# Macaron transformer block: routed experts, softcapped attention, routed experts again

A Trainium2 kernel in Tile, and a series of changes to it. Each change is traced through the code, then its result is given.

The kernel keeps all 4,096 tokens in `x` in SBUF, as 32 tiles of 128 in 8 groups, and runs a feed-forward pass, attention and a second feed-forward pass over them. In each pass `route` normalises a group, fills `xnT`, `gate`, `mask` and `xtab`, `slots` turns the masks into 128 token indices per expert, and `expert` gathers rows, multiplies and scatter-adds into `acc`. The generators `route`, `shared`, `expert` and `project` are cut at `yield`, and `Fill` issues pieces of `shared` between the others by a cost account. PE runs in program order throughout, and DVE, ACT and Pool do so during attention. Tile dependencies, pool slots (two each for the PSUM tags `big`, `mm` and `aux`) and the `finish` calls order the rest.

## The inputs

The reference program's inputs, by name, type and shape:

~~~text
L0_attn_X: float32 [16, 256, 256]
L0_attn_Wq: float32 [256, 512]
L0_attn_Wk: float32 [256, 256]
L0_attn_Wv: float32 [256, 256]
L0_attn_Wo: float32 [512, 256]
L0_ffn_w_norm: float32 [256]
L0_ffn_w_router: float32 [256, 32]
L0_ffn_w_gate: float32 [32, 256, 176]
L0_ffn_w_up: float32 [32, 256, 176]
L0_ffn_w_down: float32 [32, 176, 256]
L0_ffn_sw_gate: float32 [256, 704]
L0_ffn_sw_up: float32 [256, 704]
L0_ffn_sw_down: float32 [704, 256]
L0_ffn_w_shared_gate: float32 [256, 1]
~~~

## The kernel

This version passes the check below.

~~~python
from contextlib import ExitStack
import numpy as np
import concourse.bass as bass
import concourse.tile as tile
from concourse import mybir
from concourse._compat import with_exitstack
F32 = mybir.dt.float32
BF16 = mybir.dt.bfloat16
I32 = mybir.dt.int32
AF = mybir.ActivationFunctionType
ALU = mybir.AluOpType
AX = mybir.AxisListType
PSUM = bass.MemoryType.PSUM
DRAM = bass.MemoryType.DRAM
P = 128
NB, T, C = 16, 256, 256
NTOK = NB * T
NT = NTOK // P
GT = 4
NG = NT // GT
GW = GT * P
NH, NKV, HD = 16, 8, 32
E, TOPK, F = 32, 4, 176
FR = 64
FE = F - FR
FS = 704
FC = [(0, 128), (128, 128), (256, 128), (384, 128), (512, 128), (640, FR)]
CAP = 128
LN_EPS = 1e-5
RMS_EPS = 1e-6
SOFTCAP = 50.0
QK_SCALE = 256.0 ** -0.5
TINY = float(np.finfo(np.float32).tiny)
XW = C + E
ET = mybir.EngineType
ROUTE_FILL, SLOT_FILL, FIRST_FILL, EXPERT_FILL, SUM_FILL, PROJECT_FILL = 2.0, 1.7, 6.0, 2.4, 17.0, 1.5
LAST_FILL = 8.0
MASK_FILL, ROW_FILL = 4.0, 3.2
WARM = (9, 3)
AHEAD = 3
LOGIT_FILL = 2.5
SPARE = (1.0, 0.0, 3.0, 4.0)
PROJECT_PIECES = ((2, 1), (0, 2), (2, 1), (0, 0))
_COLS = {}
_n = 0
for _name, _w in [("ident", P), ("cos", T), ("sin", T), ("iota", CAP),
                  ("ustrict", P), ("last", 1), ("block", P // NT), ("slot", 1), ("spare", 1), ("base", 1)]:
    _COLS[_name] = (_n, _w)
    _n += _w
NCONST = _n
def _constants():
    k = np.zeros((P, NCONST), np.float32)
    def put(name, value):
        o, w = _COLS[name]
        k[: value.shape[0], o : o + w] = value
    put("ident", np.eye(P))
    inv = (1.0 / np.float32(10000.0) ** (np.arange(0, HD, 2).astype(np.float32) / np.float32(HD))).astype(np.float32)
    freqs = np.arange(T, dtype=np.float32)[:, None] * inv[None, :]
    emb = np.concatenate([freqs, freqs], -1)
    put("cos", np.tile(np.cos(emb).T, (P // HD, 1)))
    sign = np.where(np.arange(HD) < HD // 2, -1.0, 1.0)
    put("sin", np.tile(np.sin(emb).T * sign[:, None], (P // HD, 1)))
    put("iota", np.tile(np.arange(CAP) + 0.5, (P, 1)))
    p = np.arange(P)[:, None]
    blocks = np.kron(np.eye(P // NT), np.ones((NT, NT)))
    put("ustrict", blocks * np.triu(np.ones((P, P)), 1))
    put("last", p % NT == NT - 1)
    put("block", p // NT == np.arange(P // NT))
    put("slot", p + 0.5)
    put("spare", p + NTOK - P)
    put("base", p % NT * P)
    return k
@with_exitstack
def macaron_kernel(ctx: ExitStack, tc: tile.TileContext, X, Wq, Wk, Wv, Wo, w_norm, w_router, w_gate, w_up,
                   w_down, sw_gate, sw_up, sw_down, w_shared_gate, consts, out):
    nc = tc.nc
    xf = X.rearrange("b t c -> (b t) c")
    of = out.rearrange("b t c -> (b t) c")
    ctx.enter_context(tc.manual_schedule(engines={ET.PE}))
    cpool = ctx.enter_context(tc.tile_pool(name="consts", bufs=1))
    dram = ctx.enter_context(tc.tile_pool(name="dram", bufs=1, space=DRAM))
    stat = ctx.enter_context(tc.tile_pool(name="stat", bufs=3))
    rows = ctx.enter_context(tc.tile_pool(name="rows", bufs=2))
    big = ctx.enter_context(tc.tile_pool(name="big", bufs=2, space=PSUM))
    ps1 = ctx.enter_context(tc.tile_pool(name="ps1", bufs=2, space=PSUM))
    kc = cpool.tile([P, NCONST], F32, name="kc")
    x = cpool.tile([P, NT, C], F32, name="x")
    def load_x(g, parts=1):
        for i in range(g * GT, (g + 1) * GT, GT // parts):
            j = i + GT // parts
            nc.sync.dma_start(x[:, i:j, :], xf[i * P : j * P, :].rearrange("(t p) c -> p t c", p=P))
    load_x(0, 2)
    nc.sync.dma_start(kc[:, 0:P], consts[:, 0:P])
    def const(name, parts=P):
        o, w = _COLS[name]
        return kc[:parts, o : o + w]
    ident = const("ident")
    cosb = const("cos").unsqueeze(1).to_broadcast([P, 2, T])
    sinb = const("sin").unsqueeze(1).to_broadcast([P, 2, T])
    slot = const("slot")
    zero = cpool.tile([P, XW], F32, name="zero")
    nc.gpsimd.memset(zero, 0.0)
    power = cpool.tile([P, GT], F32, name="power")
    nc.gpsimd.memset(power, -0.5)
    wnorm = cpool.tile([P, 2], F32, name="wnorm")
    nc.sync.dma_start(wnorm, w_norm.rearrange("(c p) -> p c", p=P))
    wr = cpool.tile([P, 1, 2, E], F32, name="wr")
    nc.sync.dma_start(wr[:, 0], w_router.rearrange("(c p) e -> p c e", p=P))
    sw = cpool.tile([P, 2, 2 * FS], F32, name="sw")
    swv = [w.rearrange("(c p) f -> p c f", p=P) for w in (sw_gate, sw_up)]
    f0 = FC[-1][0]
    for s in range(2):
        nc.sync.dma_start(sw[:, :, s * f0 : (s + 1) * f0], swv[s][:, :, 0:f0])
        nc.sync.dma_start(sw[:, :, 2 * f0 + s * FR : 2 * f0 + (s + 1) * FR], swv[s][:, :, f0:FS])
    wg = cpool.tile([P, C], F32, name="wg")
    nc.sync.dma_start(wg, w_shared_gate.rearrange("c e -> e c").to_broadcast([P, C]))
    nc.sync.dma_start(x[:, NT - 1, :], w_norm.unsqueeze(0).to_broadcast([P, C]))
    nc.vector.tensor_mul(wg, wg, x[:, NT - 1, :])
    load_x(1)
    swd = cpool.tile([P, len(FC), C], F32, name="swd")
    nc.sync.dma_start(swd[:, 0:5, :], sw_down[0:640, :].rearrange("(c p) d -> p c d", p=P))
    nc.gpsimd.memset(swd[FR:P, 5, :], 0.0)
    nc.sync.dma_start(swd[0:FR, 5, :], sw_down[640:FS, :])
    for g in range(2, NG):
        load_x(g)
    nc.sync.dma_start(kc[:, P:], consts[:, P:])
    triu = cpool.tile([P, P], BF16, name="triu")
    nc.vector.tensor_single_scalar(triu, const("iota"), slot, ALU.is_ge)
    wq = cpool.tile([P, 2, 2, 2, P], F32, name="wq")
    wk = cpool.tile([P, 2, C], F32, name="wk")
    wv = cpool.tile([P, 2, C], F32, name="wv")
    wo = cpool.tile([P, 2, 2, C], F32, name="wo")
    def load_attention():
        for c in range(2):
            for m in range(2):
                for s in range(2):
                    tc.keep_in_program_order(nc.sync.dma_start(
                        wq[:, c, m, s].rearrange("p (i d) -> p i d", d=HD),
                        Wq[c * P : (c + 1) * P, m * 256 : (m + 1) * 256]
                        .rearrange("p (i s d) -> p s i d", s=2, d=HD)[:, s],
                    ))
        for w, given in ((wk, Wk), (wv, Wv)):
            tc.keep_in_program_order(nc.sync.dma_start(w, given.rearrange("(c p) d -> p c d", p=P)))
        for m in range(2):
            for i in range(4):
                tc.keep_in_program_order(nc.sync.dma_start(
                    wo[HD * i : HD * (i + 1), m],
                    Wo.rearrange("(m i s d) c -> m i d s c", m=2, i=4, s=2)[m, i],
                ))
    ones = cpool.tile([P, HD], F32, name="ones")
    nc.gpsimd.memset(ones, 1.0)
    def warm(count):
        pw = ps1.tile([P, C], F32, tag="aux", name="pw")
        for _ in range(count):
            nc.tensor.matmul(pw, lhsT=zero[:, 0:P], rhs=zero[:, 0:C], start=True, stop=True)
    warm(WARM[0])
    xnT = cpool.tile([P, 2, NTOK], F32, name="xnT")
    mask = cpool.tile([P, E, NT], BF16, name="mask")
    gate = cpool.tile([P, NT], F32, name="gate")
    xtab, acc = [], []
    for n in range(2):
        xt_ = dram.tile([NTOK + CAP, XW], F32, name=f"xtab{n}")
        nc.sync.dma_start(xt_[NTOK:, :], zero)
        xtab.append(xt_)
        acc.append(dram.tile([NTOK + CAP, C], F32, name=f"acc{n}"))
    def clear(n):
        r = (NTOK + CAP) // P
        tc.keep_in_program_order(
            nc.sync.dma_start(
                acc[n].rearrange("(p r) d -> p r d", r=r), zero[:, 0:C].unsqueeze(1).to_broadcast([P, r, C])
            )
        )
    def moments(g):
        mv = stat.tile([P, GT, 2], F32, name="mv", bufs=5)
        for t in range(GT):
            st = stat.tile([P, 6], F32, name="st")
            nc.vector.bn_stats(st, x[:, g * GT + t, :])
            nc.vector.bn_aggr(mv[:, t, :], st)
        return mv
    def root(name, mv, scale, add):
        s = stat.tile([P, GT], F32, name=name, bufs=5)
        nc.gpsimd.tensor_scalar(s, mv[:, :, 1], scale, add, ALU.mult, ALU.add)
        nc.gpsimd.tensor_tensor(s, s, power, ALU.pow)
        return s
    def route(n, g):
        mv = moments(g)
        s2 = root("s2", mv, 1.0 + RMS_EPS, RMS_EPS * LN_EPS)
        s1 = root("s1", mv, 1.0, LN_EPS)
        xa = stat.tile([P, GT], F32, name="xa", bufs=5)
        nc.gpsimd.tensor_scalar(xa, s1, 0.5, 1.0, ALU.mult, ALU.add)
        xb = stat.tile([P, GT], F32, name="xb", bufs=5)
        nc.gpsimd.tensor_mul(xb, s1, mv[:, :, 0])
        nc.gpsimd.tensor_scalar_mul(xb, xb, -0.5)
        yield 0.0
        xr = rows.tile([P, GT, XW], F32, name="xr")
        for t in range(GT):
            i = g * GT + t
            nc.vector.tensor_scalar(
                xr[:, t, 0:C], x[:, i, :], mv[:, t, 0:1], s2[:, t : t + 1], ALU.subtract, ALU.mult
            )
        yield 0.0
        for h in range(GT // 2):
            pt = ps1.tile([P, 2, 2, P], F32, tag="mm", name="pt")
            for j in range(2):
                t = 2 * h + j
                for c in range(2):
                    nc.tensor.transpose(pt[:, c, j, :], xr[:, t, c * P : (c + 1) * P], ident)
            i0 = (g * GT + 2 * h) * P
            for c in range(2):
                nc.scalar.activation(
                    xnT[:, c, i0 : i0 + 2 * P], pt[:, c].rearrange("p j t -> p (j t)"), AF.Identity,
                    scale=wnorm[:, c : c + 1],
                )
            yield 0.5
            if h == 0:
                for t in range(GT):
                    i = g * GT + t
                    nc.scalar.activation(
                        x[:, i, :], x[:, i, :], AF.Identity, bias=xb[:, t : t + 1], scale=xa[:, t : t + 1]
                    )
                yield 0.0
        plt = ps1.tile([P, 1, P], F32, tag="mm", name="plt")
        for s in range(1):
            for c in range(2):
                for t in range(GT):
                    i = g * GT + t
                    nc.tensor.matmul(
                        plt[E * t : E * (t + 1), s, :], lhsT=wr[:, s, c, :], rhs=xnT[:, c, i * P : (i + 1) * P],
                        start=(c == 0), stop=(c == 1),
                    )
        lt = stat.tile([P, 1, P], F32, name="lt", bufs=1)
        nc.scalar.copy(lt, plt)
        for t in range(GT):
            i = g * GT + t
            junk = stat.tile([P, C], BF16, name="junk", bufs=1)
            nc.vector.scalar_tensor_tensor(
                junk, xr[:, t, 0:C], 1.0, wg, ALU.mult, ALU.mult, accum_out=gate[:, i : i + 1]
            )
        yield 0.8
        pl = ps1.tile([P, 1, GT, E], F32, tag="mm", name="pl")
        for s in range(1):
            nc.tensor.transpose(pl[:, s].rearrange("p t e -> p (t e)"), lt[:, s, :], ident)
        mx = stat.tile([P, GT, 1], F32, name="mx")
        nc.vector.tensor_reduce(mx[:, :, 0], pl[:, 0], AX.X, ALU.max)
        ex = stat.tile([P, GT, E], F32, name="ex", bufs=2)
        nc.vector.tensor_sub(ex, pl[:, 0], mx.to_broadcast([P, GT, E]))
        yield 0.2
        nc.scalar.activation(ex, ex, AF.Exp)
        yield 0.0
        tot = stat.tile([P, GT, 1], F32, name="tot")
        nc.vector.tensor_reduce(tot[:, :, 0], ex, AX.X, ALU.add)
        nc.vector.reciprocal(tot, tot)
        pr = stat.tile([P, GT, E + 4], F32, name="pr", bufs=1)
        nc.vector.memset(pr[:, :, E : E + 4], -1.0)
        nc.vector.tensor_mul(ex, ex, tot.to_broadcast([P, GT, E]))
        nc.vector.scalar_tensor_tensor(pr[:, :, 0:E], ex, TINY, ex, ALU.is_ge, ALU.mult)
        nc.gpsimd.tensor_copy(xr[:, :, C:XW], pr[:, :, 0:E])
        nc.sync.dma_start(xtab[n][g * GW : (g + 1) * GW, :].rearrange("(t p) c -> p t c", p=P), xr)
        top = stat.tile([P, GT, 8], F32, name="top")
        hit = stat.tile([P, GT, E + 4], F32, name="hit", bufs=1)
        for t in range(GT):
            nc.vector.max(top[:, t, :], pr[:, t, 0:E])
        nc.vector.memset(top[:, :, TOPK:8], -1.0)
        for t in range(GT):
            nc.vector.match_replace(hit[:, t, :], top[:, t, :], pr[:, t, :], 2.0)
        nc.vector.tensor_single_scalar(
            mask[:, :, g * GT : (g + 1) * GT], hit[:, :, 0:E].rearrange("p t e -> p e t"), 1.5, ALU.is_gt
        )
        yield 0.0
    def slots(pool, idx, q):
        EG, NI = 8, P // NT
        NB_ = EG // NI
        iota = const("iota").unsqueeze(1).to_broadcast([P, NB_, CAP])
        block = [slice(NT * i, NT * (i + 1)) for i in range(NI)]
        pc = ps1.tile([P, NB_, P], F32, tag="mm", name="pc")
        for h in range(NB_):
            for i in range(NI):
                nc.tensor.matmul(
                    pc[block[i], h, :], lhsT=mask[:, q * EG + NI * h + i, :], rhs=triu, start=True, stop=True
                )
        cum = pool.tile([P, NB_, P + 1], F32, name="cum")
        nc.scalar.copy(cum[:, :, 0:P], pc)
        nc.vector.tensor_copy(cum[:, :, P : P + 1], const("base").unsqueeze(1).to_broadcast([P, NB_, 1]))
        cnt = pool.tile([P, NB_], F32, name="cnt")
        nc.vector.tensor_copy(cnt, cum[:, :, P - 1])
        yield 0.3
        px = ps1.tile([P, NB_], F32, tag="aux", name="px")
        nc.tensor.matmul(px, lhsT=const("ustrict"), rhs=cnt, start=True, stop=True)
        lo = pool.tile([P, NB_, 1], F32, name="lo")
        nc.vector.tensor_copy(lo[:, :, 0], px)
        hi = pool.tile([P, NB_, 1], F32, name="hi")
        nc.vector.tensor_add(hi[:, :, 0], lo[:, :, 0], cnt)
        hib = pool.tile([P, NB_, NI], F32, name="hib")
        nc.vector.tensor_mul(
            hib, hi.to_broadcast([P, NB_, NI]), const("block").unsqueeze(1).to_broadcast([P, NB_, NI])
        )
        yield 0.2
        pn = ps1.tile([P, EG], F32, tag="aux", name="pn")
        nc.tensor.matmul(
            pn, lhsT=const("last").to_broadcast([P, P]), rhs=hib.rearrange("p h i -> p (h i)"), start=True, stop=True
        )
        empty = pool.tile([P, EG], F32, name="empty")
        nc.vector.tensor_scalar(empty, pn, slot, const("spare"), ALU.is_le, ALU.mult)
        sel = pool.tile([P, NB_, CAP], F32, name="sel")
        nc.vector.tensor_tensor(sel, iota, lo.to_broadcast([P, NB_, CAP]), ALU.is_ge)
        past = pool.tile([P, NB_, CAP], F32, name="past")
        nc.vector.tensor_tensor(past, iota, hi.to_broadcast([P, NB_, CAP]), ALU.is_ge)
        nc.gpsimd.tensor_sub(sel, sel, past)
        nc.vector.tensor_add(cum[:, :, 0:P], cum[:, :, 0:P], lo.to_broadcast([P, NB_, P]))
        yield 0.2
        row = pool.tile([P, NB_, NI], F32, name="row")
        for i0 in range(0, NI, 2):
            pa = [ps1.tile([P, NB_, P + 1], F32, tag="aux", name="pa") for _ in range(2)]
            for h in range(NB_):
                for j in range(2):
                    r = block[i0 + j]
                    nc.tensor.matmul(pa[j][:, h, :], lhsT=sel[r, h, :], rhs=cum[r, h, :], start=True, stop=True)
            for j in range(2):
                at = row[:, :, i0 + j]
                le = pool.tile([P, NB_, P], F32, name="le")
                nc.vector.tensor_single_scalar(le, pa[j][:, :, 0:P], slot, ALU.is_le)
                nc.vector.tensor_reduce(at, le, AX.X, ALU.add)
                nc.vector.tensor_add(at, at, pa[j][:, :, P])
            if i0 + 2 == NI:
                nc.vector.tensor_add(idx[:, q * EG : (q + 1) * EG], row.rearrange("p h i -> p (h i)"), empty)
            yield 0.5
    def shared(pool, g, last):
        act = pool.tile([P, len(FC), GW], F32, name="act")
        cols = slice(g * GW, (g + 1) * GW)
        for k, (f0, fw) in enumerate(FC):
            if k == 3:
                sg = stat.tile([P, GT], F32, name="sg")
                nc.scalar.activation(sg, gate[:, g * GT : (g + 1) * GT], AF.Tanh, scale=0.5)
                nc.vector.tensor_scalar(sg, sg, 1.0, 0.125, ALU.add, ALU.mult)
            pg = big.tile([P, 2, GW], F32, tag="big", name="pg")
            if fw == P:
                at = [f0, FC[-1][0] + f0]
                b = pg[:, 1, :]
            else:
                at = [2 * f0]
                b = pg[fw : 2 * fw, 0, :]
            for s, w0 in enumerate(at):
                for c in range(2):
                    nc.tensor.matmul(
                        pg[:, s, :], lhsT=sw[:, c, w0 : w0 + P], rhs=xnT[:, c, cols], start=(c == 0), stop=(c == 1)
                    )
            si = act[:fw, k, :]
            nc.scalar.activation(act[:, k, :], pg[:, 0, :], AF.Tanh, scale=0.5)
            nc.vector.scalar_tensor_tensor(si, si, 1.0, pg[:fw, 0, :], ALU.add, ALU.mult)
            nc.vector.tensor_mul(si, si, b)
            yield 1.7 * len(at)
        for t in range(GT):
            i = g * GT + t
            po = ps1.tile([P, C], F32, tag="mm", name="po")
            for k in range(len(FC)):
                nc.tensor.matmul(
                    po, lhsT=act[:, k, t * P : (t + 1) * P], rhs=swd[:, k, :], start=(k == 0),
                    stop=(k == len(FC) - 1),
                )
            nc.vector.scalar_tensor_tensor(x[:, i, :], po, sg[:, t : t + 1], x[:, i, :], ALU.mult, ALU.add)
            last(i)
            yield 2.6
    def expert(pool, n, e, idx, wd):
        xg = pool.tile([P, XW], F32, name="xg", bufs=AHEAD + 3)
        nc.gpsimd.indirect_dma_start(
            out=xg, out_offset=None, in_=xtab[n],
            in_offset=bass.IndirectOffsetOnAxis(ap=idx[:, e : e + 1], axis=0),
            bounds_check=NTOK + CAP - 1, oob_is_err=True,
        )
        yield
        wgu = pool.tile([P, 2, 2 * F], F32, name="wgu", bufs=3)
        for s, w in enumerate((w_gate, w_up)):
            w = w[e].rearrange("(c p) f -> p c f", p=P)
            nc.sync.dma_start(wgu[:, :, s * FE : (s + 1) * FE], w[:, :, 0:FE])
            nc.sync.dma_start(wgu[:, :, 2 * FE + s * FR : 2 * FE + (s + 1) * FR], w[:, :, FE:F])
        nc.sync.dma_start(wd[:, 0], w_down[e, 0:FE, :])
        nc.sync.dma_start(wd[0:FR, 1], w_down[e, FE:F, :])
        pt = ps1.tile([P, 2, P], F32, tag="mm", name="pte")
        for c in range(2):
            nc.tensor.transpose(pt[:, c, :], xg[:, c * P : (c + 1) * P], ident)
        xgT = pool.tile([P, 2, P], F32, name="xgT", bufs=2)
        for c in range(2):
            nc.scalar.activation(xgT[:, c, :], pt[:, c, :], AF.Identity, scale=wnorm[:, c : c + 1])
        yield
        pg = ps1.tile([P, 3, P], F32, tag="aux", name="pge")
        for n_, w0, fw in ((0, 0, FE), (2, 2 * FE, 2 * FR), (1, FE, FE)):
            for c in range(2):
                nc.tensor.matmul(
                    pg[:fw, n_, :], lhsT=wgu[:, c, w0 : w0 + fw], rhs=xgT[:, c, :], start=(c == 0), stop=(c == 1)
                )
        si = pool.tile([FE, 2, P], F32, name="sie", bufs=2)
        a = pg[:FE].rearrange("p n t -> p t n")[:, :, 0:3:2].rearrange("p t n -> p n t")
        nc.scalar.activation(si, a, AF.Tanh, scale=0.5)
        nc.vector.scalar_tensor_tensor(si, si, 1.0, a, ALU.add, ALU.mult)
        nc.vector.tensor_mul(si[:, 0, :], si[:, 0, :], pg[:FE, 1])
        nc.vector.tensor_mul(si[:FR, 1, :], si[:FR, 1, :], pg[FR : 2 * FR, 2])
        yield
        po = ps1.tile([P, C], F32, tag="aux", name="poe")
        for k in range(2):
            nc.tensor.matmul(po, lhsT=si[:, k, :], rhs=wd[:, k, :], start=(k == 0), stop=(k == 1))
        y = pool.tile([P, C], F32, name="y", bufs=2)
        nc.vector.tensor_scalar(y, po, xg[:, C + e : C + e + 1], 0.25, ALU.mult, ALU.mult)
        nc.gpsimd.indirect_dma_start(
            out=acc[n], out_offset=bass.IndirectOffsetOnAxis(ap=idx[:, e : e + 1], axis=0),
            in_=y, in_offset=None, bounds_check=NTOK + CAP - 1, oob_is_err=True, compute_op=ALU.add,
        )
        yield
    def read_sums(pool, n, g, bufs):
        a = pool.tile([P, GT, C], F32, name="a", bufs=bufs)
        nc.sync.dma_start(a, acc[n][g * GW : (g + 1) * GW, :].rearrange("(t p) c -> p t c", p=P))
        return a
    def add_sums(g, a):
        nc.gpsimd.tensor_add(x[:, g * GT : (g + 1) * GT, :], x[:, g * GT : (g + 1) * GT, :], a)
    made = [[] for _ in range(NG)]
    def project(pool, g):
        a = read_sums(pool, 0, g, 1)
        yield 0.0
        add_sums(g, a)
        yield 0.0
        mv = moments(g)
        s1 = root("s1", mv, 1.0, LN_EPS)
        hb = stat.tile([P, GT], F32, name="hb")
        nc.gpsimd.tensor_mul(hb, s1, mv[:, :, 0])
        nc.gpsimd.tensor_scalar_mul(hb, hb, -1.0)
        yield 0.0
        for t in range(GT):
            nc.scalar.activation(
                a[:, t, :], x[:, g * GT + t, :], AF.Identity, bias=hb[:, t : t + 1], scale=s1[:, t : t + 1]
            )
        yield 0.0
        hT = pool.tile([P, 2, GW], F32, name="hT")
        for p in range(GT // 2):
            pt = ps1.tile([P, 2, 2, P], F32, tag="mm", name="pta")
            for j in range(2):
                t = 2 * p + j
                for c in range(2):
                    nc.tensor.transpose(pt[:, c, j, :], a[:, t, c * P : (c + 1) * P], ident)
            nc.scalar.copy(
                hT[:, :, 2 * p * P : 2 * (p + 1) * P].rearrange("p c (j t) -> p c j t", t=P), pt
            )
            yield 0.5
        def turned(dst, weights):
            pq = ps1.tile([P, GW], F32, tag="mm", name="pq")
            for c in range(2):
                nc.tensor.matmul(pq, lhsT=weights[:, c, :], rhs=hT[:, c, :], start=(c == 0), stop=(c == 1))
            qs = pool.tile([P, 2, T], F32, name="qs", bufs=2)
            nc.vector.stream_shuffle(
                qs.rearrange("p b t -> p (b t)"), pq, [(d + HD // 2) % HD for d in range(HD)]
            )
            dst = dst.rearrange("p (b t) -> p b t", t=T)
            nc.vector.tensor_mul(dst, pq.rearrange("p (b t) -> p b t", t=T), cosb)
            nc.gpsimd.tensor_mul(qs, qs, sinb)
            nc.gpsimd.tensor_add(dst, dst, qs)
        qT = pool.tile([P, 2, 2, GW], F32, name="qT", bufs=2)
        kT = pool.tile([P, 2, GW], F32, name="kT", bufs=2)
        made[g] += [qT, kT]
        for m in range(2):
            turned(kT[:, m, :], wk[:, :, m * P : (m + 1) * P])
            yield 1.75
            for s in range(2):
                turned(qT[:, m, s, :], wq[:, :, m, s, :])
                yield 1.75
            if m == 0:
                v = pool.tile([P, GT, NKV, HD], F32, name="v", bufs=2)
                made[g].append(v)
                for p in range(GT // 2):
                    pv = ps1.tile([P, 2, C], F32, tag="mm", name="pv")
                    for j in range(2):
                        t = 2 * p + j
                        for c in range(2):
                            nc.tensor.matmul(
                                pv[:, j, :], lhsT=hT[:, c, t * P : (t + 1) * P], rhs=wv[:, c, :], start=(c == 0),
                                stop=(c == 1),
                            )
                    nc.vector.tensor_copy(
                        v[:, 2 * p : 2 * (p + 1)].rearrange("p j h d -> p j (h d)"), pv
                    )
                    yield 1.75
    def scores(pool, u, qT, kT):
        _, b, m = u
        t0 = b * T
        made = []
        for k0, w in ((0, T), (P, P)):
            dst = pool.tile([P, 4, 2, w], F32, name=f"p{w}", bufs=2)
            sc = [big.tile([P, 2, 2 * T], F32, tag="big", name="sc") for _ in range(2)]
            for i in range(4):
                r = slice(HD * i, HD * (i + 1))
                nc.tensor.matmul(
                    sc[i // 2][:, i % 2, 0 : 2 * w].rearrange("p (s t) -> p s t", s=2),
                    lhsT=kT[r, m, t0 + k0 : t0 + k0 + P], rhs=qT[r, m, :, t0 + T - w : t0 + T],
                    start=True, stop=True,
                )
            parts = [dst[:, 2 * h : 2 * h + 2].rearrange("p j s t -> p j (s t)") for h in range(2)]
            for h in range(2):
                nc.scalar.activation(parts[h], sc[h][:, :, 0 : 2 * w], AF.Tanh, scale=QK_SCALE / SOFTCAP)
            for h in range(2):
                nc.scalar.activation(parts[h], parts[h], AF.Exp, scale=SOFTCAP)
                diag = dst[:, 2 * h : 2 * h + 2, :, 0:P].rearrange("p j s t -> p (j s) t")
                nc.gpsimd.affine_select(
                    out=diag, in_=diag, compare_op=ALU.is_ge, fill=0.0,
                    base=0, pattern=[[0, 4], [1, P]], channel_multiplier=-1,
                )
            made.append(dst)
            yield made
    def late_sums(pool, pa, pb):
        dst = pool.tile([P, 4, 2, P], F32, name="plate", bufs=1)
        nc.vector.tensor_add(dst, pa[:, :, :, P:T], pb)
        return dst
    def values(pool, u, v, pa, pb, pc, yT):
        _, b, m = u
        y = ps1.tile([P, 2, T], F32, tag="aux", name="y")
        den = ps1.tile([P, 2, T], F32, tag="aux", name="den")
        late = slice(P, T)
        va, vb = [[v[:, 2 * b + j, 4 * m + i, :] for i in range(4)] for j in range(2)]
        products = [
            (y, slice(0, T), va, pa, True, False),
            (y, late, vb, pb, False, True),
        ]
        if pc is None:
            products = [(den, slice(0, T), [ones] * 4, pa, True, False)] + products
            products += [(den, late, [ones] * 4, pb, False, True)]
        else:
            products = [(den, slice(0, P), [ones] * 4, pa[:, :, :, 0:P], True, True)] + products
            products += [(den, late, [ones] * 4, pc, True, True)]
        for dst, at, w, p, start, stop in products:
            for i in range(4):
                nc.tensor.matmul(dst[HD * i : HD * (i + 1), :, at], lhsT=w[i], rhs=p[:, i], start=start, stop=stop)
        dT = pool.tile([P, 2 * T // HD, HD], F32, name="dT")
        nc.vector.transpose(dT.rearrange("p n d -> p (n d)"), den.rearrange("p s t -> p (s t)"))
        rc = stat.tile([P, 2 * T // HD, 1], F32, name="rc")
        nc.vector.reciprocal(rc, dT[:, :, 0:1])
        rb = pool.tile([P, 2 * T // HD, HD], F32, name="rb")
        nc.vector.transpose(rb, rc.to_broadcast([P, 2 * T // HD, HD]))
        nc.vector.tensor_mul(
            yT[:, m].rearrange("p s t -> p (s t)"), y.rearrange("p s t -> p (s t)"),
            rb.rearrange("p n d -> p (n d)"),
        )
    def project_out(g, b, yT):
        for qh in range(2):
            t = g * GT + 2 * b + qh
            po = ps1.tile([P, C], F32, tag="mm", name="poa")
            for c in range(4):
                nc.tensor.matmul(
                    po, lhsT=yT[:, c // 2, c % 2, qh * P : (qh + 1) * P], rhs=wo[:, c // 2, c % 2, :],
                    start=(c == 0), stop=(c == 3),
                )
            nc.vector.tensor_add(x[:, t, :], po, x[:, t, :])
    def advance(work, count=1):
        for _ in range(count if work else 0):
            next(work, None)
    class Fill:
        def __init__(self, pool, last=lambda i: None):
            self.ready = 0
            self.done = 0
            self.left = 0.0
            self.works = [shared(pool, g, last) for g in range(NG)]
        def step(self):
            if self.done >= min(self.ready, NG):
                return None
            cost = next(self.works[self.done], None)
            if cost is None:
                self.done += 1
                return self.step()
            return cost
        def take(self, us):
            self.left += us
            while self.left > 0:
                cost = self.step()
                if cost is None:
                    self.left = 0.0
                    return
                self.left -= cost
        def finish(self, groups):
            while self.done < groups and self.step() is not None:
                pass
    def feed_forward(n, pool, works, fill):
        for g, work in works.items():
            later = [works.get(g + d) for d in range(3)]
            next(work)
            if g == 0:
                next(later[1])
            fill.take(ROUTE_FILL)
            advance(work, 2)
            advance(later[1])
            if n == 0 and g == 0:
                warm(WARM[1])
            fill.take(ROUTE_FILL)
            next(work)
            fill.ready = g + 1
            fill.take(LOGIT_FILL)
            advance(work, 2)
            advance(later[2])
            fill.take(ROUTE_FILL)
            next(work)
        if n == 0:
            clear(0)
            load_attention()
        idx = pool.tile([P, E], I32, name="idx")
        fill.take(MASK_FILL)
        with tc.tile_pool(name=f"slots{n}", bufs=4, side="right") as sp:
            works = [slots(sp, idx, q) for q in range(E // 8)]
            for step in range(5):
                for w in works:
                    next(w)
                    fill.take(SLOT_FILL if step < 3 else ROW_FILL)
        fill.take(FIRST_FILL)
        wds = [pool.tile([FE, 2, C], F32, name=f"wd{i}") for i in range(3)]
        for wd in wds:
            nc.gpsimd.memset(wd[FR:FE, 1, :], 0.0)
        steps = [expert(pool, n, e, idx, wds[e % 3]) for e in range(E)]
        for e in range(AHEAD):
            next(steps[e])
        with tc.manual_schedule(engines={ET.Pool}):
            for e in range(E + 2):
                if e + AHEAD < E:
                    next(steps[e + AHEAD])
                for late in range(3):
                    if 0 <= e - late < E:
                        next(steps[e - late], None)
                fill.take(EXPERT_FILL)
    sh = ctx.enter_context(tc.tile_pool(name="shared", bufs=1))
    fill = Fill(sh)
    proj = ExitStack()
    with tc.tile_pool(name="ffn0", bufs=1) as pool:
        first = {g: route(0, g) for g in range(NG)}
        advance(first[0], 2)
        feed_forward(0, pool, first, fill)
        clear(1)
        ordered = ExitStack()
        ordered.enter_context(tc.manual_schedule(engines={ET.DVE, ET.Activation, ET.Pool}))
        pp = proj.enter_context(tc.tile_pool(name="proj", bufs=1, side="right", reuse_waits="tile"))
        projects = {0: project(pp, 0)}
        next(projects[0])
        fill.take(SUM_FILL)
        advance(projects[0], 2)
        fill.take(FIRST_FILL)
        next(projects[0])
        fill.take(PROJECT_FILL)
        advance(projects[0], 2)
        fill.finish(2)
        projects[1] = project(pp, 1)
        for k in range(8):
            advance(projects[1], k in (0, 2, 4, 6))
            advance(projects[0])
            fill.take(PROJECT_FILL)
        advance(projects[1], 2)
        projects[2] = project(pp, 2)
        next(projects[2])
    def store(i, tiles=1):
        nc.sync.dma_start(
            of[i * P : (i + tiles) * P, :].rearrange("(t p) c -> p t c", p=P), x[:, i : i + tiles, :]
        )
    sums, late = {}, []
    def end(i, engine=nc.vector):
        if i // GT in sums:
            engine.tensor_add(x[:, i, :], x[:, i, :], sums[i // GT][:, i % GT, :])
            store(i)
        else:
            late.append(i)
    fill2 = Fill(sh, end)
    units = [(g, b, m) for g in range(NG) for b in range(2) for m in range(2)]
    with tc.tile_pool(name="attn", bufs=1, reuse_waits="tile") as pool:
        probs, outs, routing = {}, {}, {}
        def spare_time(us):
            (fill if fill.done < NG else fill2).take(us)
        for k in range(len(units) + 2):
            g, j = divmod(k, 4)
            u = units[k] if k < len(units) else None
            mine, ahead = projects.get(g + 1), projects.get(g + 2)
            def unit_values():
                if 1 <= k <= len(units):
                    d = units[k - 1]
                    if d[2] == 0:
                        outs[d[:2]] = pool.tile([P, 2, 2, T], F32, name="yT")
                    values(pool, d, made[d[0]][2], *probs.pop(d), outs[d[:2]])
            if 1 <= k <= len(units):
                d = units[k - 1]
                probs[d].append(late_sums(pool, *probs[d]) if d[0] < NG - 1 else None)
            if u:
                parts = scores(pool, u, *made[g][:2])
                next(parts)
            if k >= 2 and units[k - 2][2] == 1:
                d = units[k - 2][:2]
                project_out(*d, outs.pop(d))
            advance(mine, PROJECT_PIECES[j][0])
            if mine is None and j % 2 == 0:
                unit_values()
            if u:
                probs[u] = next(parts)
            if j == 0:
                advance(routing.get(g - 2))
            if j == 2:
                advance(routing.get(g - 2))
            if j == 3:
                advance(ahead)
            if mine is not None or j % 2:
                unit_values()
            if j == 3:
                advance(routing.get(g - 1))
            if j == 1:
                advance(routing.get(g - 2))
                if mine is None:
                    spare_time(LOGIT_FILL)
            spare_time(SPARE[j])
            if j == 3:
                advance(routing.get(g - 2))
            advance(mine, PROJECT_PIECES[j][1])
            if j == 1 and g >= 1:
                routing[g - 1] = route(1, g - 1)
                next(routing[g - 1])
                advance(routing.get(g - 2))
                fill2.ready = max(g - 1, 0)
            if j == 2:
                advance(routing.get(g - 1))
            if j == 0:
                advance(routing.get(g - 2))
            fill.finish(min(g + 3, NG))
            if j == 3:
                advance(ahead, 2)
            elif j < 2:
                advance(ahead)
            if j == 3 and g + 3 < NG:
                projects[g + 3] = project(pp, g + 3)
                next(projects[g + 3])
        advance(routing[NG - 2], 2)
        advance(routing[NG - 1])
        fill2.ready = NG - 1
        fill2.take(LAST_FILL)
        ordered.close()
    proj.close()
    with tc.tile_pool(name="ffn1", bufs=1, reuse_waits="tile") as pool:
        feed_forward(1, pool, {NG - 1: routing[NG - 1]}, fill2)
        begun = fill2.done
        with tc.tile_pool(name="sums", bufs=1, side="right", reuse_waits="tile") as sp:
            for g in range(NG):
                sums[g] = read_sums(sp, 1, g, NG)
            for g in range(begun):
                add_sums(g, sums[g])
                store(g * GT, GT)
            for i in late:
                if i // GT >= begun:
                    end(i, nc.gpsimd)
            fill2.finish(NG)
_INS = ["L0_attn_X", "L0_attn_Wq", "L0_attn_Wk", "L0_attn_Wv", "L0_attn_Wo", "L0_ffn_w_norm", "L0_ffn_w_router",
        "L0_ffn_w_gate", "L0_ffn_w_up", "L0_ffn_w_down", "L0_ffn_sw_gate", "L0_ffn_sw_up", "L0_ffn_sw_down",
        "L0_ffn_w_shared_gate"]
def kernel(**inputs):
    import concourse.bacc as bacc
    from concourse.bass_utils import run_bass_kernel_spmd
    nc = bacc.Bacc("TRN2", target_bir_lowering=False, num_devices=1)
    arrays, args = {}, []
    given = {name: np.ascontiguousarray(inputs[name]) for name in _INS}
    given["constants"] = _constants()
    for name, a in given.items():
        arrays[f"in_{name}"] = a
        args.append(nc.dram_tensor(f"in_{name}", a.shape, mybir.dt.from_np(a.dtype), kind="ExternalInput").ap())
    args.append(nc.dram_tensor("out_0", (NB, T, C), F32, kind="ExternalOutput").ap())
    with tile.TileContext(nc) as tc:
        macaron_kernel(tc, *args)
    return run_bass_kernel_spmd(nc, [arrays], core_ids=[0]).results[0]["out_0"]
~~~

## The check

Each version is built for the chip and then run in the instruction-level simulator with its race detector on. The run must end, and the outputs must be finite and agree with the reference within bounds. A version can fail by a data race (a PSUM bank conflict among them), a semaphore race, a deadlock, NaN or inf, wrong values, a read of memory that it has not written, or a refusal by the build. The simulator fills memory that was never written with NaN and refuses most reads of bytes that still belong to an earlier tile. Tile gives a tile its slot at its first write; tiles of one tag take their slots in the order in which the code first writes them, while other ready work may be reordered; a deadlock over slots is found when the kernel is built.

## Change 1, to the kernel above

~~~diff
--- before.py
+++ after.py
@@ -33,13 +33,14 @@
 TINY = float(np.finfo(np.float32).tiny)
 XW = C + E
 ET = mybir.EngineType
-ROUTE_FILL, SLOT_FILL, FIRST_FILL, EXPERT_FILL, SUM_FILL, PROJECT_FILL = 2.0, 1.7, 6.0, 2.4, 17.0, 1.5
+ROUTE_FILL, SLOT_FILL, FIRST_FILL, EXPERT_FILL, SUM_FILL, PROJECT_FILL = 2.0, 1.7, 6.0, 2.15, 17.0, 1.5
 LAST_FILL = 8.0
 MASK_FILL, ROW_FILL = 4.0, 3.2
 WARM = (9, 3)
 AHEAD = 3
 LOGIT_FILL = 2.5
 SPARE = (1.0, 0.0, 3.0, 4.0)
+LAST, BEFORE_LAST = 4 * (NG - 1), 5.0
 PROJECT_PIECES = ((2, 1), (0, 2), (2, 1), (0, 0))
 _COLS = {}
 _n = 0
@@ -182,7 +183,8 @@
         nc.gpsimd.tensor_scalar(s, mv[:, :, 1], scale, add, ALU.mult, ALU.add)
         nc.gpsimd.tensor_tensor(s, s, power, ALU.pow)
         return s
-    def route(n, g):
+    def route(n, g, rows):
+        bank = "mm" if n and g < NG - 1 else "aux"
         mv = moments(g)
         s2 = root("s2", mv, 1.0 + RMS_EPS, RMS_EPS * LN_EPS)
         s1 = root("s1", mv, 1.0, LN_EPS)
@@ -192,13 +194,19 @@
         nc.gpsimd.tensor_mul(xb, s1, mv[:, :, 0])
         nc.gpsimd.tensor_scalar_mul(xb, xb, -0.5)
         yield 0.0
-        xr = rows.tile([P, GT, XW], F32, name="xr")
+        xr = rows.tile([P, GT, XW], F32, name="xr", bufs=3 - n)
         for t in range(GT):
             i = g * GT + t
             nc.vector.tensor_scalar(
                 xr[:, t, 0:C], x[:, i, :], mv[:, t, 0:1], s2[:, t : t + 1], ALU.subtract, ALU.mult
             )
         yield 0.0
+        def mixed():
+            for t in range(GT):
+                i = g * GT + t
+                nc.scalar.activation(
+                    x[:, i, :], x[:, i, :], AF.Identity, bias=xb[:, t : t + 1], scale=xa[:, t : t + 1]
+                )
         for h in range(GT // 2):
             pt = ps1.tile([P, 2, 2, P], F32, tag="mm", name="pt")
             for j in range(2):
@@ -212,14 +220,10 @@
                     scale=wnorm[:, c : c + 1],
                 )
             yield 0.5
-            if h == 0:
-                for t in range(GT):
-                    i = g * GT + t
-                    nc.scalar.activation(
-                        x[:, i, :], x[:, i, :], AF.Identity, bias=xb[:, t : t + 1], scale=xa[:, t : t + 1]
-                    )
+            if h == 0 and n:
+                mixed()
                 yield 0.0
-        plt = ps1.tile([P, 1, P], F32, tag="mm", name="plt")
+        plt = ps1.tile([P, 1, P], F32, tag=bank, name="plt")
         for s in range(1):
             for c in range(2):
                 for t in range(GT):
@@ -237,7 +241,7 @@
                 junk, xr[:, t, 0:C], 1.0, wg, ALU.mult, ALU.mult, accum_out=gate[:, i : i + 1]
             )
         yield 0.8
-        pl = ps1.tile([P, 1, GT, E], F32, tag="mm", name="pl")
+        pl = ps1.tile([P, 1, GT, E], F32, tag=bank, name="pl")
         for s in range(1):
             nc.tensor.transpose(pl[:, s].rearrange("p t e -> p (t e)"), lt[:, s, :], ident)
         mx = stat.tile([P, GT, 1], F32, name="mx")
@@ -263,6 +267,8 @@
         nc.vector.memset(top[:, :, TOPK:8], -1.0)
         for t in range(GT):
             nc.vector.match_replace(hit[:, t, :], top[:, t, :], pr[:, t, :], 2.0)
+        if n == 0:
+            mixed()
         nc.vector.tensor_single_scalar(
             mask[:, :, g * GT : (g + 1) * GT], hit[:, :, 0:E].rearrange("p t e -> p e t"), 1.5, ALU.is_gt
         )
@@ -553,6 +559,7 @@
             self.ready = 0
             self.done = 0
             self.left = 0.0
+            self.steps = 0
             self.works = [shared(pool, g, last) for g in range(NG)]
         def step(self):
             if self.done >= min(self.ready, NG):
@@ -560,8 +567,13 @@
             cost = next(self.works[self.done], None)
             if cost is None:
                 self.done += 1
+                self.steps = 0
                 return self.step()
+            self.steps += 1
             return cost
+        def gates(self):
+            while self.steps % (len(FC) + GT) < len(FC) and self.step() is not None:
+                pass
         def take(self, us):
             self.left += us
             while self.left > 0:
@@ -580,7 +592,7 @@
             if g == 0:
                 next(later[1])
             fill.take(ROUTE_FILL)
-            advance(work, 2)
+            advance(work, 1 + n)
             advance(later[1])
             if n == 0 and g == 0:
                 warm(WARM[1])
@@ -622,7 +634,7 @@
     fill = Fill(sh)
     proj = ExitStack()
     with tc.tile_pool(name="ffn0", bufs=1) as pool:
-        first = {g: route(0, g) for g in range(NG)}
+        first = {g: route(0, g, pool) for g in range(NG)}
         advance(first[0], 2)
         feed_forward(0, pool, first, fill)
         clear(1)
@@ -683,6 +695,10 @@
                 d = units[k - 2][:2]
                 project_out(*d, outs.pop(d))
             advance(mine, PROJECT_PIECES[j][0])
+            if k == LAST:
+                fill2.step()
+            if j == 2:
+                advance(routing.get(g - 2))
             if mine is None and j % 2 == 0:
                 unit_values()
             if u:
@@ -699,16 +715,19 @@
                 advance(routing.get(g - 1))
             if j == 1:
                 advance(routing.get(g - 2))
-                if mine is None:
-                    spare_time(LOGIT_FILL)
-            spare_time(SPARE[j])
+            if k == LAST - 2:
+                fill2.gates()
+            elif LAST - 2 < k < LAST + 3:
+                if k != LAST + 1:
+                    fill2.step()
+            else:
+                spare_time(BEFORE_LAST if LAST - 4 <= k < LAST - 2 else SPARE[j])
             if j == 3:
                 advance(routing.get(g - 2))
             advance(mine, PROJECT_PIECES[j][1])
             if j == 1 and g >= 1:
-                routing[g - 1] = route(1, g - 1)
+                routing[g - 1] = route(1, g - 1, rows)
                 next(routing[g - 1])
-                advance(routing.get(g - 2))
                 fill2.ready = max(g - 1, 0)
             if j == 2:
                 advance(routing.get(g - 1))
~~~

The change parameterizes `route` by its `xr` pool, switches some `plt` and `pl` tags, delays first-pass mixing of `x`, and rearranges how attention advances `routing` and `fill2`. Two things are to be checked: whether first-pass `mixed` is issued before `shared` adds into the same tiles of `x`, and whether the advances of `routing[NG - 2]` carry it through its `xtab` and `mask` writes.

With `n == 0`, `mixed` sits in segment 8 of `route`, and `fill.ready = g + 1` follows segment 5. Only `LOGIT_FILL` and `ROUTE_FILL`, 4.5 of cost, lie between. `shared` charges 5 × 3.4 + 1.7 = 18.7 before it adds into `x`, and 29.1 per group against 8.5 taken per trip, so `mixed` is issued first.

`routing[6]` runs segments 1 to 3 at `k` 29 to 31, 4 and 5 at 32, 6 at 33, and the last `advance` adds 7 and 8. Segment 9, with the `xtab` and `mask` writes, is never issued: a second fault, of stale masks and unwritten rows rather than of space.

Pools are placed earlier, during the build. Bytes per partition held: `consts` 103,904, `stat` 5,056, `rows` 9,216, `shared` 12,288, and `ffn0` 27,776 plus three `xr` of 4,608, or 41,600. That is 172,064. The Trainium skill's page "SBUF — State Buffer" leaves about 208 KiB usable, 212,992, so about 40,928 remain. `proj` opens inside `ffn0` and asks 45,056, with `qT` alone 16,384. It cannot be placed.

Verdict: the build refuses it.

Result: the version was refused by the build.

~~~text
ValueError: Not enough space for pool "proj" with 44 kb per partition, max_allocated=0 in MemoryType.SB. There was 39.8125 kb per partition left
  Pool allocated at kernel.py:643
  line 778, in kernel: macaron_kernel(tc, *args)
~~~

## Change 2, to the kernel above

~~~diff
--- before.py
+++ after.py
@@ -250,14 +250,14 @@
         tot = stat.tile([P, GT, 1], F32, name="tot")
         nc.vector.tensor_reduce(tot[:, :, 0], ex, AX.X, ALU.add)
         nc.vector.reciprocal(tot, tot)
-        pr = stat.tile([P, GT, E + 4], F32, name="pr", bufs=1)
+        pr = stat.tile([P, GT, E + 4], F32, name="pr", bufs=2)
         nc.vector.memset(pr[:, :, E : E + 4], -1.0)
         nc.vector.tensor_mul(ex, ex, tot.to_broadcast([P, GT, E]))
         nc.vector.scalar_tensor_tensor(pr[:, :, 0:E], ex, TINY, ex, ALU.is_ge, ALU.mult)
         nc.gpsimd.tensor_copy(xr[:, :, C:XW], pr[:, :, 0:E])
         nc.sync.dma_start(xtab[n][g * GW : (g + 1) * GW, :].rearrange("(t p) c -> p t c", p=P), xr)
         top = stat.tile([P, GT, 8], F32, name="top")
-        hit = stat.tile([P, GT, E + 4], F32, name="hit", bufs=1)
+        hit = stat.tile([P, GT, E + 4], F32, name="hit", bufs=2)
         for t in range(GT):
             nc.vector.max(top[:, t, :], pr[:, t, 0:E])
         nc.vector.memset(top[:, :, TOPK:8], -1.0)
@@ -284,7 +284,7 @@
         cnt = pool.tile([P, NB_], F32, name="cnt")
         nc.vector.tensor_copy(cnt, cum[:, :, P - 1])
         yield 0.3
-        px = ps1.tile([P, NB_], F32, tag="aux", name="px")
+        px = ps1.tile([P, NB_], F32, tag="mm", name="px")
         nc.tensor.matmul(px, lhsT=const("ustrict"), rhs=cnt, start=True, stop=True)
         lo = pool.tile([P, NB_, 1], F32, name="lo")
         nc.vector.tensor_copy(lo[:, :, 0], px)
~~~

The change gives `pr` and `hit` two buffers each and moves `px` from tag `aux` to tag `mm`. Two things are to be checked: whether every byte of a `pr` slot that `match_replace` reads is written for that group, and whether `px` can always obtain an `mm` slot without waiting on work ordered after it.

`pr` is `[P, GT, E + 4]`. In every group the `memset` writes columns 32 to 35 and `scalar_tensor_tensor` writes `pr[:, :, 0:E]`, so `match_replace` finds all 36 columns written in either slot.

`px` is read by `nc.vector.tensor_copy(lo[:, :, 0], px)` in the segment that writes it. The other `mm` tiles around it, `pc` and the `po` of `shared`, are likewise read out in their own segments. Neither of the two `mm` slots is held for later work.

Space decides. `pr` and `hit` are 4 × 36 × 4 = 576 bytes per partition each, so second buffers raise `stat` from 5,056 to 6,208. When `attn` opens, `consts` holds 103,904, `rows` 9,216, `shared` 12,288 and `proj`, open until `proj.close()`, 45,056. With `stat` that is 176,672. Of the roughly 208 KiB (212,992 bytes) that the Trainium skill's page "SBUF — State Buffer" counts as usable, about 36,320 remain. `attn` needs 16,384 + 8,192 + 4,096 + 2,048 + 2,048 + 4,096 = 36,864 and cannot be placed.

Verdict: the build refuses it.

Result: the version was refused by the build.

~~~text
ValueError: Not enough space for pool "attn" with 36 kb per partition, max_allocated=0 in MemoryType.SB. There was 35.3125 kb per partition left
  Pool allocated at kernel.py:662
  line 759, in kernel: macaron_kernel(tc, *args)
~~~

## Change 3, to the kernel above

This one passes the check and is taken as given; a later change starts from it.

~~~diff
--- before.py
+++ after.py
@@ -553,6 +553,7 @@
             self.ready = 0
             self.done = 0
             self.left = 0.0
+            self.steps = 0
             self.works = [shared(pool, g, last) for g in range(NG)]
         def step(self):
             if self.done >= min(self.ready, NG):
@@ -560,8 +561,13 @@
             cost = next(self.works[self.done], None)
             if cost is None:
                 self.done += 1
+                self.steps = 0
                 return self.step()
+            self.steps += 1
             return cost
+        def gates(self):
+            while self.steps % (len(FC) + GT) < len(FC) and self.step() is not None:
+                pass
         def take(self, us):
             self.left += us
             while self.left > 0:
~~~

## Change 4, on top of change 3

~~~diff
--- before.py
+++ after.py
@@ -33,13 +33,14 @@
 TINY = float(np.finfo(np.float32).tiny)
 XW = C + E
 ET = mybir.EngineType
-ROUTE_FILL, SLOT_FILL, FIRST_FILL, EXPERT_FILL, SUM_FILL, PROJECT_FILL = 2.0, 1.7, 6.0, 2.4, 17.0, 1.5
+ROUTE_FILL, SLOT_FILL, FIRST_FILL, EXPERT_FILL, SUM_FILL, PROJECT_FILL = 2.0, 1.7, 6.0, 2.15, 17.0, 1.5
 LAST_FILL = 8.0
 MASK_FILL, ROW_FILL = 4.0, 3.2
 WARM = (9, 3)
 AHEAD = 3
 LOGIT_FILL = 2.5
 SPARE = (1.0, 0.0, 3.0, 4.0)
+LAST, BEFORE_LAST = 4 * (NG - 1), 5.0
 PROJECT_PIECES = ((2, 1), (0, 2), (2, 1), (0, 0))
 _COLS = {}
 _n = 0
@@ -182,7 +183,8 @@
         nc.gpsimd.tensor_scalar(s, mv[:, :, 1], scale, add, ALU.mult, ALU.add)
         nc.gpsimd.tensor_tensor(s, s, power, ALU.pow)
         return s
-    def route(n, g):
+    def route(n, g, rows):
+        bank = "mm" if n and g < NG - 1 else "aux"
         mv = moments(g)
         s2 = root("s2", mv, 1.0 + RMS_EPS, RMS_EPS * LN_EPS)
         s1 = root("s1", mv, 1.0, LN_EPS)
@@ -192,13 +194,19 @@
         nc.gpsimd.tensor_mul(xb, s1, mv[:, :, 0])
         nc.gpsimd.tensor_scalar_mul(xb, xb, -0.5)
         yield 0.0
-        xr = rows.tile([P, GT, XW], F32, name="xr")
+        xr = rows.tile([P, GT, XW], F32, name="xr", bufs=2 if n else 3)
         for t in range(GT):
             i = g * GT + t
             nc.vector.tensor_scalar(
                 xr[:, t, 0:C], x[:, i, :], mv[:, t, 0:1], s2[:, t : t + 1], ALU.subtract, ALU.mult
             )
         yield 0.0
+        def mixed():
+            for t in range(GT):
+                i = g * GT + t
+                nc.scalar.activation(
+                    x[:, i, :], x[:, i, :], AF.Identity, bias=xb[:, t : t + 1], scale=xa[:, t : t + 1]
+                )
         for h in range(GT // 2):
             pt = ps1.tile([P, 2, 2, P], F32, tag="mm", name="pt")
             for j in range(2):
@@ -212,14 +220,10 @@
                     scale=wnorm[:, c : c + 1],
                 )
             yield 0.5
-            if h == 0:
-                for t in range(GT):
-                    i = g * GT + t
-                    nc.scalar.activation(
-                        x[:, i, :], x[:, i, :], AF.Identity, bias=xb[:, t : t + 1], scale=xa[:, t : t + 1]
-                    )
+            if h == 0 and n:
+                mixed()
                 yield 0.0
-        plt = ps1.tile([P, 1, P], F32, tag="mm", name="plt")
+        plt = ps1.tile([P, 1, P], F32, tag=bank, name="plt")
         for s in range(1):
             for c in range(2):
                 for t in range(GT):
@@ -237,7 +241,7 @@
                 junk, xr[:, t, 0:C], 1.0, wg, ALU.mult, ALU.mult, accum_out=gate[:, i : i + 1]
             )
         yield 0.8
-        pl = ps1.tile([P, 1, GT, E], F32, tag="mm", name="pl")
+        pl = ps1.tile([P, 1, GT, E], F32, tag=bank, name="pl")
         for s in range(1):
             nc.tensor.transpose(pl[:, s].rearrange("p t e -> p (t e)"), lt[:, s, :], ident)
         mx = stat.tile([P, GT, 1], F32, name="mx")
@@ -263,6 +267,8 @@
         nc.vector.memset(top[:, :, TOPK:8], -1.0)
         for t in range(GT):
             nc.vector.match_replace(hit[:, t, :], top[:, t, :], pr[:, t, :], 2.0)
+        if n == 0:
+            mixed()
         nc.vector.tensor_single_scalar(
             mask[:, :, g * GT : (g + 1) * GT], hit[:, :, 0:E].rearrange("p t e -> p e t"), 1.5, ALU.is_gt
         )
@@ -579,14 +585,14 @@
         def finish(self, groups):
             while self.done < groups and self.step() is not None:
                 pass
-    def feed_forward(n, pool, works, fill):
+    def feed_forward(n, pool, works, fill, routed=None):
         for g, work in works.items():
             later = [works.get(g + d) for d in range(3)]
             next(work)
             if g == 0:
                 next(later[1])
             fill.take(ROUTE_FILL)
-            advance(work, 2)
+            advance(work, 1 + n)
             advance(later[1])
             if n == 0 and g == 0:
                 warm(WARM[1])
@@ -599,11 +605,12 @@
             fill.take(ROUTE_FILL)
             next(work)
         if n == 0:
+            routed.close()
             clear(0)
             load_attention()
         idx = pool.tile([P, E], I32, name="idx")
         fill.take(MASK_FILL)
-        with tc.tile_pool(name=f"slots{n}", bufs=4, side="right") as sp:
+        with tc.tile_pool(name=f"slots{n}", bufs=4, side="right", reuse_waits="tile") as sp:
             works = [slots(sp, idx, q) for q in range(E // 8)]
             for step in range(5):
                 for w in works:
@@ -628,9 +635,11 @@
     fill = Fill(sh)
     proj = ExitStack()
     with tc.tile_pool(name="ffn0", bufs=1) as pool:
-        first = {g: route(0, g) for g in range(NG)}
+        rows0 = ExitStack()
+        xrows = rows0.enter_context(tc.tile_pool(name="rows0", bufs=3, side="right"))
+        first = {g: route(0, g, xrows) for g in range(NG)}
         advance(first[0], 2)
-        feed_forward(0, pool, first, fill)
+        feed_forward(0, pool, first, fill, rows0)
         clear(1)
         ordered = ExitStack()
         ordered.enter_context(tc.manual_schedule(engines={ET.DVE, ET.Activation, ET.Pool}))
@@ -689,6 +698,10 @@
                 d = units[k - 2][:2]
                 project_out(*d, outs.pop(d))
             advance(mine, PROJECT_PIECES[j][0])
+            if k == LAST:
+                fill2.step()
+            if j == 2:
+                advance(routing.get(g - 2))
             if mine is None and j % 2 == 0:
                 unit_values()
             if u:
@@ -705,16 +718,19 @@
                 advance(routing.get(g - 1))
             if j == 1:
                 advance(routing.get(g - 2))
-                if mine is None:
-                    spare_time(LOGIT_FILL)
-            spare_time(SPARE[j])
+            if k == LAST - 2:
+                fill2.gates()
+            elif LAST - 2 < k < LAST + 3:
+                if k != LAST + 1:
+                    fill2.step()
+            else:
+                spare_time(BEFORE_LAST if LAST - 4 <= k < LAST - 2 else SPARE[j])
             if j == 3:
                 advance(routing.get(g - 2))
             advance(mine, PROJECT_PIECES[j][1])
             if j == 1 and g >= 1:
-                routing[g - 1] = route(1, g - 1)
+                routing[g - 1] = route(1, g - 1, rows)
                 next(routing[g - 1])
-                advance(routing.get(g - 2))
                 fill2.ready = max(g - 1, 0)
             if j == 2:
                 advance(routing.get(g - 1))
@@ -728,6 +744,8 @@
             if j == 3 and g + 3 < NG:
                 projects[g + 3] = project(pp, g + 3)
                 next(projects[g + 3])
+        advance(routing[NG - 2])
+        fill2.take(LOGIT_FILL)
         advance(routing[NG - 2], 2)
         advance(routing[NG - 1])
         fill2.ready = NG - 1
~~~

The change puts first-pass `xr` tiles in a right-side pool `rows0`, closed before `slots0` opens, delays first-pass mixing, and rearranges the advances of `routing` and `fill2`. Two things are to be checked: whether `slots0` tiles wait for all accesses to the `xr` bytes they reuse, and whether `routing[NG - 2]` is advanced through its `xtab` and `mask` writes.

`routed.close()` stands after the route loop. By then every first-pass `route` has run its 8 segments: group 0 has two before the loop and 1 + 1 + 1 + 2 + 1 inside it, and the others get segments 1 and 2 through `later`. The transposes, `junk` reads, gpsimd copy and `xtab` DMA of each `xr` are thus traced before `slots0` opens on the same side. A tile's release depends on all its accessors, and Tile adds the waits for bytes that are reused; `proj`, in the passing kernel, takes the right-side bytes of `slots0` under the same `reuse_waits="tile"`.

`mixed` is now in segment 8, and `ready` rises after segment 5. The 4.5 of fill between them is below the 18.7 that `shared` charges before touching `x`, and a trip takes 8.5 against 29.1 per group, so raw reads, mixing and addition keep their order.

`routing[6]` runs segment 1 at `k` 29, 2 at 30, 3 at 31, 4 and 5 at 32, and 6 at 33. The three advances after the loop issue 7, 8 and 9. Segment 9 contains the `xtab` DMA and the `mask` write, and it precedes `feed_forward(1, ...)`, whose `slots` reads `mask` and whose `expert` gathers from `xtab`.

Verdict: it passes the check.

Result: the version passed the check.

## Change 5, on top of change 4

~~~diff
--- before.py
+++ after.py
@@ -39,8 +39,8 @@
 WARM = (9, 3)
 AHEAD = 3
 LOGIT_FILL = 2.5
-SPARE = (1.0, 0.0, 3.0, 4.0)
-LAST, BEFORE_LAST = 4 * (NG - 1), 5.0
+SPARE = (0.0, 0.0, 2.0, 3.0)
+LAST = 4 * (NG - 1)
 PROJECT_PIECES = ((2, 1), (0, 2), (2, 1), (0, 0))
 _COLS = {}
 _n = 0
@@ -723,8 +723,8 @@
             elif LAST - 2 < k < LAST + 3:
                 if k != LAST + 1:
                     fill2.step()
-            else:
-                spare_time(BEFORE_LAST if LAST - 4 <= k < LAST - 2 else SPARE[j])
+            elif not LAST - 5 <= k < LAST - 2:
+                spare_time(SPARE[j])
             if j == 3:
                 advance(routing.get(g - 2))
             advance(mine, PROJECT_PIECES[j][1])
~~~

The change lowers three entries of `SPARE`, removes `BEFORE_LAST`, and issues no spare work for the three units before `LAST - 2`. Two things are to be checked: whether `fill` still finishes each group before `route(1, ...)` overwrites its `xnT` and `gate`, and whether every tile that `fill2` leaves for later is still summed and stored exactly once.

`fill.finish(min(g + 3, NG))` stands in all 34 trips and does not look at `SPARE`; `fill.ready` is 8 after the first pass. For r up to 6, `route(1, r)` begins to overwrite group r of `xnT` in segment 3, at `k` = 4(r + 1) + 3, and overwrites that of `gate` in segment 6, two trips later; `route(1, 7)` does both after the 34 trips. Trip 4(r + 1) has already finished min(r + 4, 8) groups of `fill`, and these include r. All 8 are finished from `k` = 20, so the direct `fill2` calls at 26 to 30 cannot mix two users of the single `act` buffer.

Less spare work only leaves `fill2` further behind. While `sums` is empty, `end` appends the tile to `late`. `done` rises only when a group's generator is exhausted, after all four of its `last(i)` calls. Groups below `begun` get one `add_sums` and one `store` for the group. Tiles of `late` at or above `begun` go through `end` once, and `fill2.finish(NG)` reaches the tiles not yet issued. These three sets are disjoint and cover all 32 tiles, whatever value `begun` has.

Verdict: it passes the check.

Result: the version passed the check.

## Change 6, to the kernel above

~~~diff
--- before.py
+++ after.py
@@ -33,13 +33,14 @@
 TINY = float(np.finfo(np.float32).tiny)
 XW = C + E
 ET = mybir.EngineType
-ROUTE_FILL, SLOT_FILL, FIRST_FILL, EXPERT_FILL, SUM_FILL, PROJECT_FILL = 2.0, 1.7, 6.0, 2.4, 17.0, 1.5
+ROUTE_FILL, SLOT_FILL, FIRST_FILL, EXPERT_FILL, SUM_FILL, PROJECT_FILL = 2.0, 1.7, 6.0, 2.15, 17.0, 1.5
 LAST_FILL = 8.0
 MASK_FILL, ROW_FILL = 4.0, 3.2
 WARM = (9, 3)
 AHEAD = 3
 LOGIT_FILL = 2.5
 SPARE = (1.0, 0.0, 3.0, 4.0)
+LAST, BEFORE_LAST = 4 * (NG - 1), 5.0
 PROJECT_PIECES = ((2, 1), (0, 2), (2, 1), (0, 0))
 _COLS = {}
 _n = 0
~~~

The change lowers `EXPERT_FILL` from 2.4 to 2.15 and defines the constants `LAST` and `BEFORE_LAST`. Two things are to be checked: whether `shared` has finished each group's additions to `x` before `project` takes that group's `moments`, and whether the new constants use only names already defined and replace none that the kernel uses.

One group of `shared` charges 5 × 3.4 + 1.7 + 4 × 2.6 = 29.1. Before `advance(projects[0], 2)` issues the first `moments`, the fills are 64 in the route loop, 4 for `MASK_FILL`, 46 in `slots`, 6, then 34 × 2.15 = 73.1 and 17: together 210.1, or seven groups. Group 0 is long complete. `fill.finish(2)` stands before `project(pp, 1)`. For group r from 2 up, `moments` is issued at `k` = 4(r - 2) + 1, and trip 4(r - 2) has already run `fill.finish(min(g + 3, NG))`, which is r + 1 groups. Every addition that the first pass's `shared` makes to a group of `x` therefore precedes the statistics that `project` takes from it.

The shift only moves pieces between `yield`s. Each segment of `shared` and `expert` reads out its own PSUM tiles, so no `mm`, `aux` or `big` slot stays held across a cut.

`NG` is `NT // GT` = 8, defined above the new line, so `LAST` is 28 and `BEFORE_LAST` 5.0. `LAST_FILL`, the parameter `last` and the key `"last"` are different names, and no line reads the two constants.

Verdict: it passes the check.

Result: the version passed the check.
